# A change to a kernel

A Trainium2 kernel in raw Bass. Each change is traced through the code before it is run; then its result is given, and at the end why.

## The inputs

From the reference program:

~~~python
kernel_name = 'mk_adj_preln_d1_adj_r2_d8f14c'
_drawn_inputs = setup_inputs
def setup_inputs(seed: int=0):
    np.random.seed(seed)
    _w = jnp.asarray
    def _rec_inputs():
        import jax
        import jax.numpy as jnp
        _gk = jax.random.key(seed)
        x = -0.0005207 + 1.001 * jax.random.normal(jax.random.fold_in(_gk, 1), (4096, 128), jnp.float32)
        _a = jax.random.bernoulli(jax.random.fold_in(_gk, 2), 0.000488281, (4096, 4096))
        _a = jnp.logical_or(_a, jnp.swapaxes(_a, -1, -2))
        _a = jnp.logical_or(_a, jnp.eye(4096, dtype=bool))
        adj = _a.astype(jnp.int32)
        return (x, adj)
    x, adj = _rec_inputs()
    def _L0_gnn_setup():
        import jax, jax.numpy as jnp
        import numpy as np
        N = 4096
        D_IN = 128
        D_OUT = 128
        NEG_INF = -9000000000000000.0
        key = jax.random.key(seed)
        k1, k2, k3, k4 = jax.random.split(key, 4)
        node_features = jax.random.normal(k1, (N, D_IN), dtype=jnp.float32)
        adjacency_matrix = jax.random.randint(k2, (N, N), 0, 2, dtype=jnp.int32)
        W = jax.random.normal(k3, (D_OUT, D_IN), dtype=jnp.float32) / np.sqrt(D_IN)
        b_W = jnp.zeros((D_OUT,), dtype=jnp.float32)
        a_vec = jax.random.normal(k4, (2 * D_OUT,), dtype=jnp.float32) / np.sqrt(2 * D_OUT)
        b_a = jnp.zeros((1,), dtype=jnp.float32)
        return {'node_features': node_features, 'adjacency_matrix': adjacency_matrix, 'W': W, 'b_W': b_W, 'a_vec': a_vec, 'b_a': b_a}
    _L0_gnn_all = _L0_gnn_setup()
    _L0_gnn_in = {k: v for k, v in _L0_gnn_all.items() if k in ('W', 'b_W', 'a_vec', 'b_a')}
    del _L0_gnn_all
    return {'x': x, 'adj': adj, 'L0_gnn_W': _L0_gnn_in['W'], 'L0_gnn_b_W': _L0_gnn_in['b_W'], 'L0_gnn_a_vec': _L0_gnn_in['a_vec'], 'L0_gnn_b_a': _L0_gnn_in['b_a']}
def setup_inputs(seed=0):
    import zlib
    import numpy as np
    out = dict(_drawn_inputs(seed))
    spreads = {'L0_gnn_b_W': (0.0, 0.1)}
    factors = {}
    for name, (base, spread) in spreads.items():
        noise = np.random.default_rng([zlib.crc32(name.encode()), seed]).standard_normal(out[name].shape)
        drawn = base * np.exp(spread * noise) if base else spread * noise
        out[name] = jnp.asarray(drawn.astype(out[name].dtype))
    for name, factor in factors.items():
        out[name] = (out[name] * factor).astype(out[name].dtype)
    return out
~~~

## The kernel

This version passes the check below. Parts that the changes do not touch are left out, as marked.

~~~python
import math
from contextlib import ExitStack
import concourse.bass as bass
from concourse import mybir
P = 128
ALU = mybir.AluOpType
ACT = mybir.ActivationFunctionType
F32 = mybir.dt.float32
I32 = mybir.dt.int32
I16 = mybir.dt.int16
BF16 = mybir.dt.bfloat16
F16 = mybir.dt.float16
AX_X = mybir.AxisListType.X
RMAX = bass.bass_isa.ReduceOp.max
LN_EPS = 1e-5
# ... lines 16 to 30 stand in the diff
    S, T, H0, ONE, HC = 0, 1, 2, 2 + DOUT, 3 + DOUT
    CT = 4
    NCH = NT // CT
    GI = 8
    GC = GI * P
    NG = N // GC
    PAIRS = NT // 2
# ... lines 38 to 47 stand in the diff
        def sem(name):
            return ctx.enter_context(nc.semaphore(name))
        adj_sb = sb("adj_sb", [P, HELD, 2 * GC], I32)
        v = sb("v", [P, SLOTS, 2 * GC], BF16)
        cd = sb("cd", [P, 2, SLOTS, 2 * GC], F16)
        q_row = sb("q_row", [P, N], F32)
        U = sb("U", [P, NT, 2 * NF], F16)
        V = sb("V", [P, NT, 2 * NF], F16)
        H = sb("H", [P, NT, HC], F32)
        x_sb = sb("x_sb", [P, NT, DIN], F32)
# ... lines 58 to 61 left out
        Wn = sb("Wn", [P, DIN], F32)
        Wt = sb("Wt", [P, DOUT], F32)
        WT = sb("WT", [P, 2 + DOUT], F32)
        wsq = sb("wsq", [P, 2 + DOUT], F32)
        a_sb = sb("a_sb", [P, 2], F32)
        b_col = sb("b_col", [P, 1], F32)
        b_row = sb("b_row", [P, DOUT], F32)
# ... lines 69 to 71 left out
        ident = sb("ident", [P, P], F32)
# ... lines 73 to 76 left out
        rstd = sb("rstd", [P, 3, NT], F32)
        cc = sb("cc", [P, 2], F32)
        bound = sb("bound", [P, 4], F32)
        kap = sb("kap", [P, 3], F32)
        gg = sb("gg", [P, 4], F32)
# ... lines 82 to 98 stand in the diff
        tie_col = sb("tie_col", [P, 1], F32)
        warm = sb("warm", [P, 1], F32)
        ps = ctx.enter_context(nc.psum_tensor("ps", [P, 8, 512], F32))
        q_dram = nc.dram_tensor("q_dram", [N], F32, kind="Internal").ap()
        Z = xT[:].rearrange("p (g d) -> p g d", d=DIN)
        prod = fin[:, :, :].rearrange("p a b -> p (a b)").rearrange("p (s u j n) -> p s u j n", s=2, u=2, j=CT)
        adj_loaded = [sem(f"adj_loaded{i}") for i in range(HELD)]
        xt_loaded = [sem(f"xt_loaded{i}") for i in range(NCH)]
        x_loaded = [sem(f"x_loaded{i}") for i in range(len(SETS))]
        wn_loaded = sem("wn_loaded")
        wt_loaded = sem("wt_loaded")
        b_loaded = sem("b_loaded")
        ba_loaded = sem("ba_loaded")
        b_row_loaded = sem("b_row_loaded")
        constants_ready = sem("constants_ready")
        ident_ready = sem("ident_ready")
        centre_ready = sem("centre_ready")
# ... lines 116 to 123 left out
        g_ready = sem("g_ready")
        roots_ready = sem("roots_ready")
        cc_ready = sem("cc_ready")
# ... lines 127 to 132 left out
        h_ready = sem("h_ready")
        var_ready = sem("var_ready")
        std_ready = sem("std_ready")
        rstd_ready = sem("rstd_ready")
        scores_ready = sem("scores_ready")
        p_ready = sem("p_ready")
# ... lines 139 to 146 stand in the diff
        t_spread = sem("t_spread")
        t_bounds = sem("t_bounds")
        shift_ready = sem("shift_ready")
        weights_ready = sem("weights_ready")
        scaled_ready = sem("scaled_ready")
        ones_ready = sem("ones_ready")
# ... lines 153 to 157 left out
        exponents_ready = sem("exponents_ready")
        factors_ready = sem("factors_ready")
        gate_ready = sem("gate_ready")
        xb_ready = sem("xb_ready")
# ... lines 162 to 167 left out
        evacuated = sem("evacuated")
# ... lines 169 to 174 left out
        bad_ready = sem("bad_ready")
        flag_ready = sem("flag_ready")
# ... lines 177 to 182 left out
        gen_scores = sem("gen_scores")
        gen_weights = sem("gen_weights")
        gen_turned = sem("gen_turned")
        gen_copied = sem("gen_copied")
        gen_products = sem("gen_products")
        gen_rows = sem("gen_rows")
# ... lines 189 to 195 stand in the diff
            def step(ins):
                count[0] += 1
                ins.then_inc(s, 1)
                eng.wait_ge(s, count[0])
            return step
        with nc.Block() as block:
            @block.sync
            def _(sp):
# ... lines 204 to 216 stand in the diff
                for m in range(NM):
                    group, at = divmod(m, PAIRS)
                    if m >= HELD:
                        sp.wait_ge(v_ready, 2 * (m - HELD) + 2)
                    sp.dma_start(adj_sb[:, m % HELD, :].rearrange("p (a n) -> p a n", a=2),
# ... lines 222 to 229 stand in the diff
                                     ).then_inc(q_rest_loaded, 16)
                    if group >= 1 and at == PAIRS - 4:
                        store(2 * group - 2)
                        store(2 * group - 1)
                store(2 * NG - 2)
                store(2 * NG - 1)
# ... lines 236 to 244 stand in the diff
                        act.wait_ge(h_done, c - 1)
                    nc.scalar.activation(hT[:, (c % 2) * CT * P:(c % 2 + 1) * CT * P], ps[:, c % 2, :],
                                         ACT.Relu).then_inc(relu_ready, 1)
                def take_chunk(c):
                    act.wait_ge(h_done, c + 1)
                    k = 2 + 2 * (c % 2)
                    nc.scalar.activation(
# ... lines 252 to 271 stand in the diff
                        for j in range(CT):
                            g = c * CT + j
                            ins = nc.scalar.activation(prod[:, c % 2, u, j, :], H[:, g, H0:HC], ACT.Copy,
                                                       scale=ewr[:, u, g:g + 1])
                        ins.then_inc(product_ready, 1)
                        act.wait_ge(product_ready, 2 * c + u + 1)
                        nc.scalar.activation(data[:, c * CT:(c + 1) * CT, 0:NF], prod[:, c % 2, u, :, :],
                                             ACT.Copy).then_inc(high, 1)
                def c_part(m):
                    act.wait_ge(v_ready, 2 * m + 2)
                    if m >= SLOTS:
                        act.wait_ge(mm_done, m - SLOTS + 1)
                    nc.scalar.activation(cd[:, 0, m % SLOTS, :], v[:, m % SLOTS, :], ACT.Sigmoid,
                                         bias=tie_col[:, 0:1], scale=STEEP).then_inc(c_ready, 1)
                def evacuate(group, half):
# ... lines 287 to 292 left out
                    for k in range(4 * half, 4 * half + 4):
                        g = GI * group + k
                        ins = nc.scalar.activation(fin[:, k, :], ps[:, k, 0:2 * NF], ACT.Copy, scale=ab[:, 0, g:g + 1])
                        if group < NG - 1:
# ... lines 297 to 343 stand in the diff
                for m in range(EARLY, NM):
                    group, at = divmod(m, PAIRS)
                    if group == 0 and at % 2 == 0 and at // 2 + 1 < NCH:
                        highs(at // 2 + 1)
                    c_part(m)
                    if group >= 1 and at == 1:
                        if group == 1:
                            act.wait_ge(factors_ready, 1)
                        evacuate(group - 1, 0)
                        evacuate(group - 1, 1)
                evacuate(NG - 1, 0)
                evacuate(NG - 1, 1)
            @block.vector
            def _(dve):
                step_ = chained(dve, dve_chain)
                def difference(m, side):
                    group, at = divmod(m, PAIRS)
                    if m == PAIRS and side == 0:
                        dve.wait_ge(q_rest_loaded, 16)
                    if side == 0:
                        dve.wait_ge(adj_loaded[m % HELD], 16 * (m // HELD + 1))
                        if m >= SLOTS + EARLY:
                            dve.wait_ge(c_ready, m - SLOTS - EARLY + 1)
                    nc.vector.scalar_tensor_tensor(v[:, m % SLOTS, side * GC:(side + 1) * GC],
                                                   adj_sb[:, m % HELD, side * GC:(side + 1) * GC],
                                                   pcol[:, 2 * at + side:2 * at + side + 1],
                                                   q_row[:, group * GC:(group + 1) * GC],
                                                   ALU.min, ALU.subtract).then_inc(v_ready, 1)
                def d_part(m):
                    dve.wait_ge(v_ready, 2 * m + 2)
                    if m >= SLOTS:
                        dve.wait_ge(mm_done, m - SLOTS + 1)
                    nc.vector.tensor_scalar(cd[:, 1, m % SLOTS, :], v[:, m % SLOTS, :].bitcast(I16),
                                            float(NOT_CONNECTED), None, ALU.is_lt).then_inc(d_ready, 1)
                def c_early_part(m):
                    dve.wait_ge(v_ready, 2 * m + 2)
                    nc.vector.tensor_scalar(cd[:, 0, m % SLOTS, :], v[:, m % SLOTS, :],
                                            0.0, None, ALU.is_ge).then_inc(c_early, 1)
                def inverse_sums(group, half):
# ... lines 383 to 385 left out
                    nc.vector.reciprocal(rden[:, r], fin[:, 4 * half:4 * half + 4, DOUT]).then_inc(rden_ready, 1)
                def rescale(group, half):
                    r = slice(GI * group + 4 * half, GI * group + 4 * half + 4)
                    dve.wait_ge(rden_ready, 2 * group + half + 1)
                    nc.vector.tensor_scalar(rg[:, r], rden[:, r], gg[:, 2:3], None, ALU.mult).then_inc(rg_ready, 1)
                def sums(half):
                    group = NG - 1
                    for k in range(4 * half, 4 * half + 4):
                        g = GI * group + k
                        dve.wait_ge(evacuated, g + 1)
                        ins = nc.vector.scalar_tensor_tensor(fin[:, k, 0:NF], ps[:, k, 2 * NF:3 * NF], ab[:, 1, g:g + 1],
                                                             fin[:, k, 0:NF], ALU.mult, ALU.add)
                    ins.then_inc(sums_ready, 1)
                def join(half):
                    k = slice(4 * half, 4 * half + 4)
                    dve.wait_ge(sums_ready, half + 1)
                    nc.vector.tensor_tensor(fin[:, k, 0:NF], fin[:, k, 0:NF], fin[:, k, NF:2 * NF],
                                            ALU.add).then_inc(joined, 1)
                def rows(half):
                    group = NG - 1
                    dve.wait_ge(rg_ready, 2 * group + half + 1)
                    dve.wait_ge(xb_ready, NG)
                    for k in range(4 * half, 4 * half + 4):
                        g = GI * group + k
                        ins = nc.vector.scalar_tensor_tensor(Z[:, g, :], fin[:, k, 0:DOUT], rg[:, g:g + 1],
                                                             x_sb[:, g, :], ALU.mult, ALU.add)
                    ins.then_inc(rows_ready, 1)
                def statistics(i):
                    dve.wait_ge(x_loaded[i], 16)
                    for g in range(*SETS[i]):
                        last = nc.vector.bn_stats(stats[:, g, :], x_sb[:, g, :])
                    step_(last)
# ... lines 418 to 432 stand in the diff
                    dve.wait_ge(scores_ready, part + 1)
                    dve.wait_ge(kap_ready, 3)
                    nc.vector.tensor_scalar(qcol[:, r], st[:, r, S], kap[:, 1:2], kap[:, 2:3],
# ... lines 436 to 441 stand in the diff
                        nc.vector.tensor_tensor(data[:, c * CT:(c + 1) * CT, NF:2 * NF], prod[:, c % 2, u, :, :],
                                                data[:, c * CT:(c + 1) * CT, 0:NF], ALU.subtract).then_inc(low, 1)
                step_(nc.vector.memset(ramp[:, 0:1], 0.0))
                for w in (1, 2, 4, 8, 16):
                    step_(nc.vector.tensor_scalar(ramp[:, w:2 * w], ramp[:, 0:w], float(w), None, ALU.add))
                step_(nc.vector.transpose(turned[:], ramp[:]))
                dve.wait_ge(constants_ready, 3)
                for k in range(0, P, 32):
                    ins = nc.vector.tensor_tensor(ident[k:k + 32, k:k + 32], ramp[k:k + 32, :], turned[k:k + 32, :],
# ... lines 451 to 453 left out
                nc.vector.tensor_scalar(centre[:], ident[:], -1.0 / DIN, None, ALU.add).then_inc(centre_ready, 1)
                statistics(0)
                dve.wait_ge(norms_summed, 1)
                nc.vector.tensor_reduce(gg[:, 0:1], ps[:, 4, 0:DOUT], AX_X, ALU.max).then_inc(norm_ready, 1)
# ... lines 458 to 460 left out
                nc.vector.tensor_tensor(cc[:, 0:1], cc[:, 1:2], ps[:, 6, 1:2], ALU.add).then_inc(cc_ready, 1)
                statistics(1)
                dve.wait_ge(cc_ready, 1)
                step_(nc.vector.scalar_tensor_tensor(bound[:, 2:3], cc[:, 0:1], -1.0, cc[:, 0:1], ALU.mult, ALU.max))
                dve.wait_ge(roots_ready, 1)
                step_(nc.vector.scalar_tensor_tensor(bound[:, 3:4], bound[:, 0:1], bound[:, 2:3], bound[:, 1:2],
                                                     ALU.add, ALU.max))
                step_(nc.vector.tensor_scalar(bound[:, 3:4], bound[:, 3:4], 1.01 / HALF, 1e-30, ALU.mult, ALU.max))
                nc.vector.reciprocal(kap[:, 0:1], bound[:, 3:4]).then_inc(kap_ready, 1)
                dve.wait_ge(kap_ready, 1)
                nc.vector.tensor_scalar(kap[:, 1:2], kap[:, 0:1], -1.0, None, ALU.mult).then_inc(kap_ready, 1)
                dve.wait_ge(kap_ready, 2)
                nc.vector.tensor_scalar(kap[:, 2:3], cc[:, 0:1], kap[:, 1:2], CENTRE, ALU.mult, ALU.add).then_inc(kap_ready, 1)
                dve.wait_ge(roots_ready, 2)
# ... lines 475 to 516 stand in the diff
                    if group == 0 and at % 2 == 0:
                        lows(at // 2)
                    difference(m, 0)
# ... lines 520 to 531 left out
                for half in range(2):
                    sums(half)
                    join(half)
                    inverse_sums(NG - 1, half)
                    rescale(NG - 1, half)
                    rows(half)
                dve.wait_ge(rows_ready, 2 * NG)
# ... lines 539 to 547 stand in the diff
                nc.gpsimd.memset(zero_col[:], 0.0).then_inc(constants_ready, 1)
                nc.gpsimd.memset(ident[:], 0.0).then_inc(constants_ready, 1)
# ... lines 550 to 552 left out
                def add_rows(group, half):
                    k = slice(4 * half, 4 * half + 4)
                    r = slice(GI * group + 4 * half, GI * group + 4 * half + 4)
                    pool.wait_ge(evacuated, GI * group + 4 * half + 4)
                    step(nc.gpsimd.tensor_tensor(fin[:, k, 0:NF], fin[:, k, 0:NF], fin[:, k, NF:2 * NF], ALU.add))
                    nc.gpsimd.tensor_tensor(fin[:, k, 0:NF], fin[:, k, 0:NF], fd[:, k, :], ALU.add).then_inc(joined, 1)
                    pool.wait_ge(rg_ready, 2 * group + half + 1)
                    step(nc.gpsimd.tensor_tensor(fin[:, k, 0:DOUT], fin[:, k, 0:DOUT],
                                                 rg[:, r].rearrange("p (n a) -> p n a", a=1).to_broadcast([P, 4, DOUT]),
# ... lines 562 to 588 stand in the diff
                def centre_chunk(c):
                    pe.wait_ge(xt_loaded[c], 16)
                    if c >= 2:
                        pe.wait_ge(relu_ready, c - 1)
                    nc.tensor.matmul(ps[:, c % 2, :], centre[:], xT[:, c * CT * P:(c + 1) * CT * P],
                                     start=True, stop=True).then_inc(centred, 1)
                def h_chunk(c):
# ... lines 596 to 601 stand in the diff
                        last = nc.tensor.matmul(ps[:, 2 + 2 * (c % 2) + j // 2, at:at + 2 + DOUT],
                                                hT[:, tile * P:(tile + 1) * P], WT[:], start=(j % 2 == 0),
                                                stop=(j % 2 == 1), skip_group_check=True)
                    last.then_inc(h_done, 1)
                def products(m, half):
                    group, at = divmod(m, PAIRS)
                    for side in range(2):
                        jt = 2 * at + side
                        for k in range(4 * half, 4 * half + 4):
# ... lines 611 to 614 left out
                            for part in range(2):
                                last = nc.tensor.matmul(ps[:, k, 2 * NF:3 * NF], d, V[:, jt, part * NF:(part + 1) * NF],
                                                        start=False, stop=(jt == NT - 1), skip_group_check=True)
                    return last
                def masks(m):
                    if m < EARLY:
                        pe.wait_ge(c_early, m + 1)
                    else:
                        pe.wait_ge(c_ready, m - EARLY + 1)
                    pe.wait_ge(d_ready, m + 1)
# ... lines 625 to 643 stand in the diff
                        pe.wait_ge(norm_ready, 1)
# ... lines 645 to 651 stand in the diff
                        for g in range(GI):
                            last = nc.tensor.matmul(ps[:, 6 + g // CT, (g % CT) * P:(g % CT + 1) * P],
# ... lines 654 to 670 stand in the diff
                    if group >= 1:
                        pe.wait_ge(evacuated, GI * (group - 1) + 4)
# ... lines 673 to 675 left out
                    if group >= 1:
                        pe.wait_ge(evacuated, GI * group)
# ... lines 678 to 686 left out
                    products(last + 1, 0).then_inc(acc_done, 1)
                    products(last, 1).then_inc(mm_done, 1)
                    products(last + 1, 1).then_inc(mm_done, 1)
        with nc.Block() as block:
            flat = adj_sb[:, :, :].rearrange("p a n -> p (a n)")
            conn = flat[:, 0:N]
            score = flat[:, N:2 * N].bitcast(F32)
            masks_flat = cd[:, :, :, :].rearrange("p b a n -> p (b a n)")
            keep = masks_flat[:, 0:2 * N].bitcast(F32)
# ... lines 696 to 710 left out
            def _(dve):
                with dve.If(needed(dve) > 0):
                    for g in range(NT):
                        nc.vector.tensor_scalar(H[:, g, H0:ONE], H[:, g, H0:ONE], rstd[:, 1, g:g + 1], None,
                                                ALU.mult).then_inc(gen_h, 1)
                    for g in range(NT):
                        if g >= 1:
                            dve.wait_ge(gen_spread, g)
                        nc.vector.tensor_scalar(diag[:], ident[:], st[:, g, T:T + 1], None, ALU.mult).then_inc(gen_diag, 1)
                        dve.wait_ge(gen_spread, g + 1)
                        nc.vector.tensor_copy(t_row[:, g * P:(g + 1) * P], ps[:, 0, 0:P]).then_inc(gen_t, 1)
                    dve.wait_ge(gen_t, NT)
                    with dve.Fori(0, NT) as g:
                        g1 = bass.ds(g, 1)
                        done = [0]
                        def step(ins):
                            done[0] += 1
                            ins.then_inc(gen_dve, 1)
                            dve.wait_ge(gen_dve, g * STEPS + done[0])
                        dve.wait_ge(gen_adj, g * 16 + 16)
                        step(nc.vector.tensor_scalar(score, t_row, st[:, g1, S], cc[:, 0:1], ALU.add, ALU.add))
                        step(nc.vector.scalar_tensor_tensor(score, score, SLOPE, score, ALU.mult, ALU.max))
                        step(nc.vector.tensor_scalar(keep, conn, 0.0, None, ALU.is_gt))
# ... lines 734 to 740 stand in the diff
                                                       x_sb[:, g1, :], ALU.mult, ALU.add).then_inc(gen_rows, 1)
                        assert done[0] == STEPS
            @block.scalar
            def _(act):
# ... lines 745 to 751 stand in the diff
                            nc.scalar.activation(pT[:, 0:512], ps[:, 0, :], ACT.Copy).then_inc(gen_copied, 1)
                            act.wait_ge(gen_products, g * (NT // 4) + q + 1)
            @block.tensor
            def _(pe):
                with pe.If(needed(pe) > 0):
                    pe.wait_ge(gen_h, NT)
                    for g in range(NT):
# ... lines 759 to 761 left out
                        nc.tensor.matmul(ps[:, 0, 0:P], ones[:], diag[:], start=True, stop=True).then_inc(gen_spread, 1)
# ... lines 763 to 778 left out
def kernel(**inputs):
    import numpy as np
# ... lines 781 to 783 left out
    arrays, aps = {}, {}
    for name in _INS:
# ... lines 786 to 796 stand in the diff
~~~

## The check

Each version is built for the chip and then run in the instruction-level simulator with its race detector on. The run must end, and the outputs must be finite and agree with the reference within bounds. A version can fail by a data race, a semaphore race, a deadlock, NaN or inf, wrong values, a read of memory that it has not written, or a refusal by the build. The simulator fills memory that was never written with NaN and refuses most reads of bytes that still belong to an earlier tile. The race detector takes semaphore waits and drains, with what follows from them, as order. Queue order serves between TensorE's matmuls and transposes, except in the row-tile case below; on another engine it does not order a compute instruction's write after an earlier compute instruction's read, whatever the distance. It also counts as data races, when nothing orders them, two engines on one PSUM bank and 32-partition quadrant, reads included; two matmuls from different row tiles of one tiling mode into one bank and quadrant; and two Pool instructions in which different Q7 cores both read or both write the same 16 partitions, the cores being counted from each operand's start partition. A wait on an engine's compute instruction covers its earlier compute instructions. Most reads of SBUF or PSUM bytes last written under another tensor's name are refused, padding included.

## Change 1, to the kernel above

~~~diff
--- before.py
+++ after.py
@@ -16,15 +16,16 @@
 SLOPE = 0.2
 NEG_INF = -9e15
 SHIFT = 13 * math.log(2.0)
+SHIFT_MAX = 1.9
 SPREAD_MAX = 8.0
 CENTRE = 0.75
 HALF = 0.2
 NOT_CONNECTED = 0xBEF3 - 0x10000
 STEEP = 2.0 ** 30
 TIE = 32.0
-def gat_layer_kernel(nc, x, x_t, adj, adj_t, W, W_t, b_W, a_pairs, b_a, out):
-    N, DIN = x.shape
-    DOUT = W.shape[0]
+def gat_layer_kernel(nc, x_p, x_t, adj, adj_t, W, W_t, b_W, a_pairs, b_a, out):
+    DOUT, DIN = W.shape
+    N = adj.shape[0]
     assert DIN == P and DOUT == P and N % P == 0
     NT = N // P
     NF = DOUT + 1
@@ -38,10 +39,11 @@
     NM = NG * PAIRS
     HELD = 4
     SLOTS = 4
-    EARLY = 2
+    EARLY = 4
     STEPS = 7
     SETS = ((0, 4), (4, 8), (8, 16), (16, 24), (24, 32))
     PARTS = ((0, GI), (GI, NT))
+    LAST_SET = (1, 4)
     with ExitStack() as ctx:
         def sb(name, shape, dt):
             return ctx.enter_context(nc.sbuf_tensor(name, shape, dt))
@@ -82,17 +84,16 @@
         st = sb("st", [P, NT, 2], F32)
         pcol = sb("pcol", [P, NT], F32)
         qcol = sb("qcol", [P, NT], F32)
-        qT = sb("qT", [NT, P], F32)
         zz = sb("zz", [P, 3, NT], F32)
         ab = sb("ab", [P, 2, NT], F32)
         ew = sb("ew", [P, 2, NT], F32)
         ewr = sb("ewr", [P, 2, NT], F32)
-        tt = sb("tt", [P, 8], F32)
-        tx = sb("tx", [P, 2], F32)
+        tt = sb("tt", [P, 10], F32)
+        tx = sb("tx", [P, 3], F32)
         den = sb("den", [P, NT], F32)
         rg = sb("rg", [P, NT], F32)
         rden = sb("rden", [P, NT], F32)
-        bad = sb("bad", [P, NT + 3], F32)
+        bad = sb("bad", [P, NT + 4], F32)
         flag = sb("flag", [P, 1], I32)
         eps_col = sb("eps_col", [P, 1], F32)
         zero_col = sb("zero_col", [P, 1], F32)
@@ -139,8 +140,6 @@
         q_ready = sem("q_ready")
         rows_spread = sem("rows_spread")
         q_row_ready = sem("q_row_ready")
-        q_swapped = sem("q_swapped")
-        q_turned = sem("q_turned")
         q_kept = sem("q_kept")
         q_rest_loaded = sem("q_rest_loaded")
         t_limits = sem("t_limits")
@@ -189,7 +188,7 @@
         gen_stored = sem("gen_stored")
         adj_v = adj.rearrange("(g p) n -> p g n", p=P)
         adjt_v = adj_t.rearrange("(g p) n -> p g n", p=P)
-        x_v = x.rearrange("(g p) d -> p g d", p=P)
+        x_v = x_p.rearrange("p (g d) -> p g d", d=DIN)
         out_v = out.rearrange("(g p) d -> p g d", p=P)
         def chained(eng, s):
             count = [0]
@@ -204,13 +203,22 @@
                 def load_xt(c):
                     r = slice(c * CT * P, (c + 1) * CT * P)
                     sp.dma_start(xT[:, r], x_t[:, r]).then_inc(xt_loaded[c], 16)
+                def load_x(i):
+                    r = slice(*SETS[i])
+                    sp.dma_start(x_sb[:, r, :], x_v[:, r, :]).then_inc(x_loaded[i], 16)
                 load_xt(0)
-                sp.dma_start(Wn[:], W).then_inc(wn_loaded, 16)
-                sp.dma_start(a_sb[:], a_pairs).then_inc(wn_loaded, 16)
+                load_x(0)
                 load_xt(1)
-                sp.dma_start(Wt[:], W_t).then_inc(wt_loaded, 16)
-                for c in range(2, NCH):
-                    load_xt(c)
+                load_x(1)
+                load_xt(2)
+                load_xt(3)
+                load_x(2)
+                load_xt(4)
+                load_xt(5)
+                load_x(3)
+                load_xt(6)
+                load_xt(7)
+                load_x(4)
                 def store(r):
                     sp.wait_ge(rows_ready, r + 1)
                     sp.dma_start(out_v[:, 4 * r:4 * r + 4, :], Z[:, 4 * r:4 * r + 4, :]).then_inc(stored, 16)
@@ -222,8 +230,11 @@
                                  adjt_v[:, 2 * at:2 * at + 2, group * GC:(group + 1) * GC]
                                  ).then_inc(adj_loaded[m % HELD], 16)
                     if m == HELD:
-                        sp.wait_ge(q_turned, 1)
-                        sp.dma_start(q_dram.rearrange("(g p) -> g p", p=P), qT[:]).then_inc(q_kept, 16)
+                        sp.wait_ge(q_ready, 2)
+                        sp.dma_start(q_dram.rearrange("(g p) -> p g", p=P)[:, GI:NT], qcol[:, GI:NT],
+                                     allow_slow_non_contiguous=True).then_inc(q_kept, 16)
+                        sp.dma_start(b_row[:], b_W.rearrange("(a n) -> a n", a=1).to_broadcast([P, DOUT])
+                                     ).then_inc(b_row_loaded, 16)
                     if m == HELD + 3:
                         sp.wait_ge(q_kept, 16)
                         sp.dma_start(q_row[:, GC:N], q_dram[GC:N].rearrange("(a n) -> a n", a=1).to_broadcast([P, N - GC])
@@ -236,9 +247,6 @@
                 sp.wait_ge(stored, 16 * 2 * NG)
             @block.scalar
             def _(act):
-                def load_x(i):
-                    r = slice(*SETS[i])
-                    act.dma_start(x_sb[:, r, :], x_v[:, r, :]).then_inc(x_loaded[i], 16)
                 def relu_chunk(c):
                     act.wait_ge(centred, c + 1)
                     if c >= 2:
@@ -252,20 +260,27 @@
                         H[:, c * CT:(c + 1) * CT, 0:2 + DOUT].rearrange("p (k a) n -> p k a n", k=2),
                         ps[:, k:k + 2, 0:2 * (2 + DOUT)].rearrange("p k (a n) -> p k a n", a=2),
                         ACT.Copy).then_inc(h_ready, 1)
-                def std(i):
-                    r = slice(*SETS[i])
-                    act.wait_ge(var_ready, i + 1)
+                def std(part):
+                    r = slice(*PARTS[part])
+                    act.wait_ge(var_ready, LAST_SET[part] + 1)
                     nc.scalar.activation(rstd[:, 0, r], mv[:, r, 1], ACT.Sqrt, bias=eps_col[:, 0:1]).then_inc(std_ready, 1)
                 def spread_rows():
                     act.wait_ge(rows_spread, 1)
                     for k in range(2):
                         nc.scalar.activation(q_row[:, k * 512:(k + 1) * 512], ps[:, 6 + k, :],
                                              ACT.Copy).then_inc(q_row_ready, 1)
+                def weights(part):
+                    r = slice(*PARTS[part])
+                    act.wait_ge(scores_ready, part + 1)
+                    if part == 0:
+                        act.wait_ge(shift_ready, 1)
+                    nc.scalar.activation(ew[:, 0, r], st[:, r, T], ACT.Exp, bias=tt[:, 4:5])
+                    nc.scalar.activation(ew[:, 1, r], st[:, r, T], ACT.Exp, bias=tt[:, 5:6],
+                                         scale=SLOPE).then_inc(weights_ready, 1)
                 def highs(c):
-                    if c == 0:
-                        act.wait_ge(scaled_ready, 1)
-                        act.wait_ge(ones_ready, 1)
-                        act.wait_ge(h_ready, NCH)
+                    act.wait_ge(scaled_ready, 1 if c < GI // CT else 2)
+                    act.wait_ge(ones_ready, 1 if c < GI // CT else 2)
+                    act.wait_ge(h_ready, c + 1)
                     for u, data, high, low in ((0, U, u_high, u_low), (1, V, v_high, v_low)):
                         if c >= 2:
                             act.wait_ge(low, c - 1)
@@ -297,47 +312,40 @@
                             ins = nc.scalar.activation(fd[:, k, :], ps[:, k, 2 * NF:3 * NF], ACT.Copy,
                                                        scale=ab[:, 1, g:g + 1])
                         ins.then_inc(evacuated, 1)
-                load_x(0)
+                act.dma_start(Wn[:], W).then_inc(wn_loaded, 16)
+                act.dma_start(a_sb[:], a_pairs).then_inc(wn_loaded, 16)
+                act.dma_start(Wt[:], W_t).then_inc(wt_loaded, 16)
                 act.dma_start(b_col[:], b_W.rearrange("(p a) -> p a", a=1)).then_inc(b_loaded, 16)
                 act.dma_start(ba_row[:], b_a.rearrange("(a n) -> a n", a=1).to_broadcast([P, 1])).then_inc(ba_loaded, 16)
-                for i in range(1, len(SETS)):
-                    load_x(i)
-                act.dma_start(b_row[:], b_W.rearrange("(a n) -> a n", a=1).to_broadcast([P, DOUT])).then_inc(b_row_loaded, 16)
                 act.wait_ge(constants_ready, 1)
                 nc.scalar.activation(warm[:], zero_col[:], ACT.Sqrt)
                 act.wait_ge(wt_loaded, 16)
                 nc.scalar.activation(wsq[:, 2:2 + DOUT], Wt[:], ACT.Square).then_inc(squares_ready, 1)
                 nc.scalar.activation(WT[:, 2:2 + DOUT], Wt[:], ACT.Copy).then_inc(wT_ready, 1)
+                relu_chunk(0)
                 act.wait_ge(wa_done, 1)
                 nc.scalar.activation(WT[:, 0:2], ps[:, 5, 0:2], ACT.Copy).then_inc(wa_ready, 1)
                 nc.scalar.activation(wsq[:, 0:2], ps[:, 5, 0:2], ACT.Square).then_inc(wa_ready, 1)
-                relu_chunk(0)
+                relu_chunk(1)
                 act.wait_ge(wa_summed, 1)
                 nc.scalar.activation(bound[:, 0:2], ps[:, 7, 0:2], ACT.Sqrt, scale=1.02 * DIN).then_inc(roots_ready, 1)
                 act.wait_ge(norm_ready, 1)
                 nc.scalar.activation(gg[:, 1:2], gg[:, 0:1], ACT.Sqrt, scale=1.02 * DIN).then_inc(roots_ready, 1)
+                std(0)
+                nc.scalar.activation(warm[:], zero_col[:], ACT.Exp)
                 for c in range(NCH):
-                    if c + 1 < NCH:
+                    if c >= 1 and c + 1 < NCH:
                         relu_chunk(c + 1)
                     take_chunk(c)
-                    if c == 0:
-                        std(0)
-                    if c == 1:
+                    if c == 3:
+                        spread_rows()
+                        weights(0)
+                    if c == 4:
+                        highs(0)
+                    if c == 6:
                         std(1)
-                    if c == 3:
-                        std(2)
-                    if c == 5:
-                        std(3)
-                        spread_rows()
-                std(4)
-                nc.scalar.activation(warm[:], zero_col[:], ACT.Exp)
-                act.wait_ge(shift_ready, 1)
-                nc.scalar.activation(ew[:, 0, :], st[:, :, T], ACT.Exp, bias=tt[:, 4:5])
-                nc.scalar.activation(ew[:, 1, :], st[:, :, T], ACT.Exp, bias=tt[:, 5:6],
-                                     scale=SLOPE).then_inc(weights_ready, 1)
-                act.wait_ge(q_swapped, 1)
-                nc.scalar.activation(qT[:], ps[0:NT, 2, 0:P], ACT.Copy).then_inc(q_turned, 1)
-                highs(0)
+                        nc.scalar.activation(warm[:], zero_col[:], ACT.Exp)
+                weights(1)
                 act.wait_ge(exponents_ready, 1)
                 nc.scalar.activation(ab[:], zz[:, 1:3, :], ACT.Exp).then_inc(factors_ready, 1)
                 highs(1)
@@ -418,15 +426,18 @@
                     for g in range(*SETS[i]):
                         last = nc.vector.bn_aggr(mv[:, g, :], stats[:, g, :])
                     last.then_inc(var_ready, 1)
-                def inverse(i):
-                    r = slice(*SETS[i])
-                    dve.wait_ge(std_ready, i + 1)
+                def inverse(part):
+                    r = slice(*PARTS[part])
+                    dve.wait_ge(std_ready, part + 1)
                     nc.vector.reciprocal(rstd[:, 1, r], rstd[:, 0, r]).then_inc(rstd_ready, 1)
+                    dve.wait_ge(rstd_ready, part + 1)
+                    dve.wait_ge(g_ready, 1)
+                    step_(nc.vector.tensor_scalar(rstd[:, 2, r], rstd[:, 1, r], gg[:, 3:4], None, ALU.mult))
                 def scores(part):
                     r = slice(*PARTS[part])
                     n = PARTS[part][1] - PARTS[part][0]
-                    dve.wait_ge(rstd_ready, 2 if part == 0 else len(SETS))
-                    dve.wait_ge(h_ready, 2 if part == 0 else NCH)
+                    dve.wait_ge(h_ready, PARTS[part][1] // CT)
+                    nc.vector.reciprocal(H[:, r, ONE], rstd[:, 2, r]).then_inc(ones_ready, 1)
                     nc.vector.tensor_tensor(st[:, r, :], H[:, r, 0:2],
                                             rstd[:, 1, r].rearrange("p (n a) -> p n a", a=1).to_broadcast([P, n, 2]),
                                             ALU.mult).then_inc(scores_ready, 1)
@@ -436,6 +447,17 @@
                                             ALU.mult, ALU.add).then_inc(q_ready, 1)
                     nc.vector.tensor_scalar(pcol[:, r], st[:, r, T], kap[:, 0:1], CENTRE,
                                             ALU.mult, ALU.add).then_inc(p_ready, 1)
+                def scale_weights(part):
+                    r = slice(*PARTS[part])
+                    n = PARTS[part][1] - PARTS[part][0]
+                    dve.wait_ge(weights_ready, part + 1)
+                    nc.vector.tensor_tensor(ewr[:, :, r], ew[:, :, r], rstd[:, 2:3, r].to_broadcast([P, 2, n]),
+                                            ALU.mult).then_inc(scaled_ready, 1)
+                def early(m):
+                    difference(m, 0)
+                    difference(m, 1)
+                    d_part(m)
+                    c_early_part(m)
                 def lows(c):
                     for u, data, high, low in ((0, U, u_high, u_low), (1, V, v_high, v_low)):
                         dve.wait_ge(high, c + 1)
@@ -475,42 +497,38 @@
                 step_(nc.vector.tensor_scalar(gg[:, 2:3], gg[:, 1:2], 1e-30, None, ALU.max))
                 nc.vector.reciprocal(gg[:, 3:4], gg[:, 2:3]).then_inc(g_ready, 1)
                 inverse(0)
-                inverse(1)
                 statistics(2)
                 scores(0)
-                inverse(2)
+                dve.wait_ge(scores_ready, 1)
+                nc.vector.tensor_reduce(tt[:, 0:1], st[:, 0:GI, T], AX_X, ALU.max).then_inc(t_limits, 1)
                 statistics(3)
-                inverse(3)
-                statistics(4)
-                inverse(4)
-                scores(1)
-                dve.wait_ge(scores_ready, 2)
-                nc.vector.tensor_reduce(tt[:, 0:1], st[:, :, T], AX_X, ALU.max)
-                nc.vector.tensor_reduce(tt[:, 1:2], st[:, :, T], AX_X, ALU.min, negate=True).then_inc(t_limits, 1)
-                dve.wait_ge(g_ready, 1)
-                step_(nc.vector.tensor_scalar(rstd[:, 2, :], rstd[:, 1, :], gg[:, 3:4], None, ALU.mult))
-                nc.vector.reciprocal(H[:, :, ONE], rstd[:, 2, :]).then_inc(ones_ready, 1)
                 dve.wait_ge(t_spread, 1)
-                nc.vector.tensor_reduce(tx[:, 0:1], ps[:, 0, 0:P], AX_X, ALU.max).then_inc(t_bounds, 1)
-                nc.vector.tensor_reduce(tx[:, 1:2], ps[:, 1, 0:P], AX_X, ALU.max).then_inc(t_bounds, 1)
+                nc.vector.tensor_reduce(tx[:, 0:1], ps[:, 5, 0:P], AX_X, ALU.max).then_inc(t_bounds, 1)
                 dve.wait_ge(t_bounds, 1)
                 nc.vector.tensor_scalar(tt[:, 4:5], tx[:, 0:1], -1.0, SHIFT, ALU.mult, ALU.add)
                 nc.vector.tensor_scalar(tt[:, 5:6], tx[:, 0:1], -SLOPE, SHIFT, ALU.mult, ALU.add).then_inc(shift_ready, 1)
+                nc.vector.tensor_tensor(tt[:, 6:7], tx[:, 0:1], cc[:, 0:1], ALU.add).then_inc(t_bounds, 1)
+                statistics(4)
+                scale_weights(0)
+                dve.wait_ge(p_ready, 1)
+                dve.wait_ge(q_row_ready, 2)
+                early(0)
+                lows(0)
+                inverse(1)
+                early(1)
+                scores(1)
+                dve.wait_ge(scores_ready, 2)
+                nc.vector.tensor_reduce(tt[:, 2:3], st[:, :, T], AX_X, ALU.max)
+                nc.vector.tensor_reduce(tt[:, 3:4], st[:, :, T], AX_X, ALU.min, negate=True).then_inc(t_limits, 1)
+                dve.wait_ge(t_bounds, 2)
+                step_(nc.vector.tensor_scalar(zz[:, 0, :], st[:, :, S], tt[:, 6:7], 1.0 - SLOPE, ALU.add, ALU.mult))
+                nc.vector.tensor_scalar(zz[:, 1, :], zz[:, 0, :], 0.0, None, ALU.min)
+                nc.vector.tensor_scalar(zz[:, 2, :], zz[:, 0, :], -1.0, 0.0, ALU.mult, ALU.min).then_inc(exponents_ready, 1)
+                scale_weights(1)
+                early(2)
+                lows(1)
+                early(3)
                 dve.wait_ge(p_ready, 2)
-                dve.wait_ge(q_row_ready, 2)
-                difference(0, 0)
-                dve.wait_ge(weights_ready, 1)
-                nc.vector.tensor_tensor(ewr[:], ew[:], rstd[:, 2:3, :].to_broadcast([P, 2, NT]),
-                                        ALU.mult).then_inc(scaled_ready, 1)
-                difference(0, 1)
-                d_part(0)
-                c_early_part(0)
-                lows(0)
-                for m in range(1, EARLY):
-                    difference(m, 0)
-                    difference(m, 1)
-                    d_part(m)
-                    c_early_part(m)
                 for m in range(EARLY, NM):
                     group, at = divmod(m, PAIRS)
                     past = group - 1
@@ -539,9 +557,9 @@
                 dve.wait_ge(gate_ready, 1)
                 nc.vector.tensor_scalar(bad[:, 0:NT], den[:], 0.0, -1.0, ALU.is_gt, ALU.mult).then_inc(bad_ready, 1)
                 dve.wait_ge(bad_ready, 1)
-                nc.vector.tensor_reduce(bad[:, NT + 1:NT + 2], bad[:, 0:NT + 1], AX_X, ALU.max).then_inc(bad_ready, 1)
+                nc.vector.tensor_reduce(bad[:, NT + 2:NT + 3], bad[:, 0:NT + 2], AX_X, ALU.max).then_inc(bad_ready, 1)
                 dve.wait_ge(bad_ready, 3)
-                nc.vector.tensor_scalar(flag[:], bad[:, NT + 2:NT + 3], 1.0, None, ALU.add).then_inc(flag_ready, 1)
+                nc.vector.tensor_scalar(flag[:], bad[:, NT + 3:NT + 4], 1.0, None, ALU.add).then_inc(flag_ready, 1)
             @block.gpsimd
             def _(pool):
                 step = chained(pool, pool_chain)
@@ -562,27 +580,29 @@
                                                  ALU.mult))
                     pool.wait_ge(xb_ready, group + 1)
                     nc.gpsimd.tensor_tensor(Z[:, r, :], fin[:, k, 0:DOUT], x_sb[:, r, :], ALU.add).then_inc(rows_ready, 1)
-                pool.wait_ge(t_bounds, 2)
-                pool.wait_ge(cc_ready, 1)
-                step(nc.gpsimd.tensor_tensor(tt[:, 6:7], tx[:, 0:1], cc[:, 0:1], ALU.add))
-                step(nc.gpsimd.tensor_scalar(zz[:, 0, :], st[:, :, S], tt[:, 6:7], 1.0 - SLOPE, ALU.add, ALU.mult))
-                nc.gpsimd.tensor_scalar(zz[:, 1, :], zz[:, 0, :], 0.0, None, ALU.min)
-                nc.gpsimd.tensor_scalar(zz[:, 2, :], zz[:, 0, :], -1.0, 0.0, ALU.mult, ALU.min).then_inc(exponents_ready, 1)
-                step(nc.gpsimd.tensor_tensor(tt[:, 7:8], tx[:, 0:1], tx[:, 1:2], ALU.add))
-                nc.gpsimd.tensor_scalar(bad[:, NT:NT + 1], tt[:, 7:8], SPREAD_MAX, -1.0, ALU.is_le,
+                def add_b(group):
+                    r = slice(GI * group, GI * (group + 1))
+                    nc.gpsimd.tensor_tensor(x_sb[:, r, :], x_sb[:, r, :],
+                                            b_row[:].rearrange("p (a n) -> p a n", a=1).to_broadcast([P, GI, DIN]),
+                                            ALU.add).then_inc(xb_ready, 1)
+                pool.wait_ge(t_limits, 2)
+                nc.gpsimd.partition_all_reduce(tx[:, 1:3], tt[:, 2:4], P, RMAX).then_inc(t_limits, 1)
+                pool.wait_ge(t_limits, 3)
+                step(nc.gpsimd.tensor_tensor(tt[:, 8:9], tx[:, 1:2], tx[:, 2:3], ALU.add))
+                step(nc.gpsimd.tensor_tensor(tt[:, 9:10], tx[:, 1:2], tx[:, 0:1], ALU.subtract))
+                nc.gpsimd.tensor_scalar(bad[:, NT:NT + 1], tt[:, 8:9], SPREAD_MAX, -1.0, ALU.is_le, ALU.mult)
+                nc.gpsimd.tensor_scalar(bad[:, NT + 1:NT + 2], tt[:, 9:10], SHIFT_MAX, -1.0, ALU.is_le,
                                         ALU.mult).then_inc(gate_ready, 1)
                 pool.wait_ge(b_row_loaded, 16)
                 pool.wait_ge(var_ready, len(SETS))
-                for q in range(NG):
-                    r = slice(GI * q, GI * (q + 1))
-                    nc.gpsimd.tensor_tensor(x_sb[:, r, :], x_sb[:, r, :],
-                                            b_row[:].rearrange("p (a n) -> p a n", a=1).to_broadcast([P, GI, DIN]),
-                                            ALU.add).then_inc(xb_ready, 1)
+                pool.wait_ge(evacuated, 4)
                 for group in range(NG - 1):
+                    add_b(group)
                     for half in range(2):
                         add_rows(group, half)
+                add_b(NG - 1)
                 pool.wait_ge(bad_ready, 2)
-                nc.gpsimd.partition_all_reduce(bad[:, NT + 2:NT + 3], bad[:, NT + 1:NT + 2], P,
+                nc.gpsimd.partition_all_reduce(bad[:, NT + 3:NT + 4], bad[:, NT + 2:NT + 3], P,
                                                RMAX).then_inc(bad_ready, 1)
             @block.tensor
             def _(pe):
@@ -596,6 +616,8 @@
                     pe.wait_ge(relu_ready, c + 1)
                     if c >= 2:
                         pe.wait_ge(h_ready, c - 1)
+                    if c == 5:
+                        pe.wait_ge(t_bounds, 1)
                     for j in range(CT):
                         at = (j % 2) * (2 + DOUT)
                         tile = (c % 2) * CT + j
@@ -625,19 +647,19 @@
                     if m < PAIRS:
                         pe.wait_ge(u_low, m // 2 + 1)
                         pe.wait_ge(v_low, m // 2 + 1)
+                pe.wait_ge(centre_ready, 1)
+                centre_chunk(0)
                 pe.wait_ge(constants_ready, 3)
                 pe.wait_ge(wn_loaded, 32)
                 nc.tensor.matmul(ps[:, 5, 0:2], Wn[:], a_sb[:], start=True, stop=True).then_inc(wa_done, 1)
                 pe.wait_ge(b_loaded, 16)
                 nc.tensor.matmul(ps[:, 6, 0:2], b_col[:, 0:1].to_broadcast([P, P]), a_sb[:], start=True,
                                  stop=True).then_inc(cc_done, 1)
-                pe.wait_ge(centre_ready, 1)
-                centre_chunk(0)
                 pe.wait_ge(squares_ready, 1)
                 nc.tensor.matmul(ps[:, 4, 0:DOUT], ones[:], wsq[:, 2:2 + DOUT], start=True, stop=True).then_inc(norms_summed, 1)
+                centre_chunk(1)
                 pe.wait_ge(wa_ready, 2)
                 nc.tensor.matmul(ps[:, 7, 0:2], ones[:], wsq[:, 0:2], start=True, stop=True).then_inc(wa_summed, 1)
-                centre_chunk(1)
                 pe.wait_ge(wT_ready, 1)
                 for c in range(NCH):
                     if c == 1:
@@ -645,7 +667,7 @@
                     h_chunk(c)
                     if c + 2 < NCH:
                         centre_chunk(c + 2)
-                    if c == 4:
+                    if c == 3:
                         pe.wait_ge(cc_ready, 1)
                         pe.wait_ge(roots_ready, 1)
                         pe.wait_ge(q_ready, 1)
@@ -654,17 +676,13 @@
                                                     qcol[:, g:g + 1].to_broadcast([P, P]), ident[:],
                                                     start=(g % CT == 0), stop=(g % CT == CT - 1), skip_group_check=True)
                         last.then_inc(rows_spread, 1)
-                pe.wait_ge(t_limits, 1)
-                for k in range(2):
-                    last = nc.tensor.matmul(ps[:, k, 0:P], tt[:, k:k + 1].to_broadcast([P, P]), ident[:],
-                                            start=True, stop=True)
-                last.then_inc(t_spread, 1)
-                pe.wait_ge(q_ready, len(PARTS))
+                        pe.wait_ge(t_limits, 1)
+                        pe.wait_ge(h_ready, c + 1)
+                        nc.tensor.matmul(ps[:, 5, 0:P], tt[:, 0:1].to_broadcast([P, P]), ident[:],
+                                         start=True, stop=True).then_inc(t_spread, 1)
+                pe.wait_ge(t_bounds, 1)
+                pe.wait_ge(q_row_ready, 2)
                 pe.wait_ge(h_ready, NCH)
-                nc.tensor.transpose(ps[0:NT, 2, 0:P], qcol[:], ident[:]).then_inc(q_swapped, 1)
-                pe.wait_ge(t_bounds, 2)
-                pe.wait_ge(q_row_ready, 2)
-                pe.wait_ge(q_turned, 1)
                 for group in range(NG):
                     first, last = group * PAIRS, (group + 1) * PAIRS - 2
                     masks(first)
@@ -734,7 +752,7 @@
                         step(nc.vector.tensor_tensor(score, score, keep, ALU.mult))
                         step(nc.vector.tensor_scalar(keep, keep, -1.0, -NEG_INF, ALU.add, ALU.mult))
                         step(nc.vector.tensor_tensor(score, score, keep, ALU.add))
-                        nc.vector.tensor_reduce(tt[:, 2:3], score, AX_X, ALU.max, negate=True).then_inc(gen_scores, 1)
+                        nc.vector.tensor_reduce(tt[:, 7:8], score, AX_X, ALU.max, negate=True).then_inc(gen_scores, 1)
                         dve.wait_ge(gen_products, g * (NT // 4) + NT // 4)
                         step(nc.vector.reciprocal(rden[:, g1], den[:, g1]))
                         nc.vector.scalar_tensor_tensor(Z[:, g1, :], ps[:, 4:5, 0:DOUT], rden[:, g1],
@@ -745,7 +763,7 @@
                 with act.If(needed(act) > 0):
                     with act.Fori(0, NT) as g:
                         act.wait_ge(gen_scores, g + 1)
-                        nc.scalar.activation(keep, score, ACT.Exp, bias=tt[:, 2:3],
+                        nc.scalar.activation(keep, score, ACT.Exp, bias=tt[:, 7:8],
                                              accum_out=den[:, bass.ds(g, 1)]).then_inc(gen_weights, 1)
                         for q in range(NT // 4):
                             act.wait_ge(gen_turned, g * (NT // 4) + q + 1)
@@ -786,11 +804,12 @@
         arrays[f"in_{name}"] = np.ascontiguousarray(inputs[name])
     for name in ("x", "adj", "L0_gnn_W"):
         arrays[f"in_{name}_t"] = np.ascontiguousarray(np.asarray(inputs[name]).T)
+    arrays["in_x_p"] = np.ascontiguousarray(arrays["in_x"].reshape(-1, P, P).transpose(1, 0, 2)).reshape(P, -1)
     arrays["in_L0_gnn_a_pairs"] = np.ascontiguousarray(np.asarray(inputs["L0_gnn_a_vec"]).reshape(2, -1).T)
     for name, a in arrays.items():
         aps[name] = nc.dram_tensor(name, a.shape, mybir.dt.from_np(a.dtype), kind="ExternalInput").ap()
     out = nc.dram_tensor("out", arrays["in_x"].shape, mybir.dt.float32, kind="ExternalOutput").ap()
-    gat_layer_kernel(nc, aps["in_x"], aps["in_x_t"], aps["in_adj"], aps["in_adj_t"], aps["in_L0_gnn_W"], aps["in_L0_gnn_W_t"],
+    gat_layer_kernel(nc, aps["in_x_p"], aps["in_x_t"], aps["in_adj"], aps["in_adj_t"], aps["in_L0_gnn_W"], aps["in_L0_gnn_W_t"],
                      aps["in_L0_gnn_b_W"], aps["in_L0_gnn_a_pairs"], aps["in_L0_gnn_b_a"], out)
     r = run_bass_kernel_spmd(nc, [arrays], core_ids=[0])
     return r.results[0]["out"]
~~~

### Trace

1. Hunks in order.
- Constants and signature: `SHIFT_MAX` is new, `x` becomes `x_p`, N is taken from `adj`.
- `EARLY` goes from 2 to 4; `LAST_SET = (1, 4)` is new.
- `qT` goes; `tt` has 10 columns, `tx` 3, `bad` NT+4; `q_swapped` and `q_turned` go.
- SP: x loads move here; at m == 4 `qcol[:, GI:NT]` is stored to `q_dram`, and `b_row` is loaded.
- Act: `std` by part, new `weights(part)`, new waits in `highs`, weight loads moved here, main order rewritten.
- DVE: `inverse` by part, `ones_ready` in `scores`, new `scale_weights` and `early`, order rewritten.
- Pool: spread check through `partition_all_reduce`, `add_b` inside the group loop.
- PE: `centre_chunk(0)` first, row spread at c == 3, t spread into bank 5, transpose removed.
- Fallback block: `tt[:, 7:8]` replaces `tt[:, 2:3]`. Host: `in_x_p`.

2. Layout of x. `x_p` is reshaped (32,128,128), transposed (1,0,2) and flattened to [128, 4096]. `x_p.rearrange("p (g d) -> p g d", d=DIN)` gives the former `x_v`. N = `adj.shape[0]` = 4096. This agrees.

3. Removed semaphores. `q_swapped` and `q_turned` lose the transpose, the Act copy, PE's wait and SP's wait together. SP now waits `q_ready` 2, raised by `scores(1)` after it writes `qcol[:, 8:32]`. The store covers `q_dram` 1024 to 4095, and the later load reads `q_dram[GC:N]` after `q_kept` 16. No unwritten DRAM is read. The Trainium skill does not say how the keyword `allow_slow_non_contiguous` is treated by the builder; the pattern itself is 24 single-element runs per partition, far below the descriptor limit of the DMA page.

4. Can SP block at m == 4? It needs `v_ready` 2 and `q_ready` 2. DVE reaches `scores(1)` after `early(0)` and `early(1)`, which use loads m = 0 and 1, issued without waits. `early(2)` and `early(3)` use loads 2 and 3. No cycle here.

5. PE bank 5. `h_chunk(3)` fills banks 4 and 5. The t spread waits `h_ready` 4, hence after `take_chunk(3)`. DVE then reads bank 5 and raises `t_bounds` to 1; `h_chunk(5)`, the next writer, has `if c == 5: pe.wait_ge(t_bounds, 1)`. Bank × quadrant ordering is kept.

6. Act prologue against PE. `relu_chunk(0)` needs `centred` 1, PE's first matmul. `wa_done` follows. `relu_chunk(1)` needs `centred` 2, which PE raises after `squares_ready`, already given. `wa_summed` needs `wa_ready` 2, given. `std(0)` needs `var_ready` 2 from `statistics(1)`. In the loop, c = 3: `relu_chunk(4)` needs `centred` 5, raised after `h_chunk(2)`; `take_chunk(3)` needs `h_done` 4. `spread_rows` needs `q_ready` 1, from `scores(0)` with `h_ready` 2. `weights(0)` needs `shift_ready`, behind t spread, which needs only `h_ready` 4. All are reachable.

7. c = 4: `highs(0)` needs `scaled_ready` 1 (DVE `scale_weights(0)`, after `weights_ready` 1), `ones_ready` 1 and `h_ready` 1. c = 6: `std(1)` needs `var_ready` 5, raised by `statistics(4)`. c = 7: `take_chunk(7)`, then `weights(1)` needs `scores_ready` 2; DVE is at `scores(1)` with `h_ready` 8. Then `exponents_ready`, which DVE raises before it waits `weights_ready` 2. Then `highs(1)`. DVE: `scale_weights(1)`, `early(2)`, `lows(1)`, `early(3)`. This stretch completes.

8. Slots under `EARLY = 4`. `difference(m)` waits `c_ready` from m = 8, for value 1, and `c_ready` 1 is now `c_part(4)`, a reader of slot 0. For m = 4 the earlier readers of slot 0 are `d_part(0)` and `c_early_part(0)` on DVE; `d_part(3)`'s wait for `v_ready` 8 covers them, because difference (3,1) stands later in DVE's queue. PE's `masks` switches at the same constant. No overwrite appears.

9. Does the change of `EARLY` also shift the chunks of `highs`? The Act tail is unchanged: `for m in range(EARLY, NM)` with `if group == 0 and at % 2 == 0 and at // 2 + 1 < NCH: highs(at // 2 + 1)`. Formerly: `highs(0)`, `highs(1)`, then m = 2 gave `highs(2)`, m = 4 `highs(3)`, up to m = 12 `highs(7)`. Now the explicit calls are `highs(0)` at c == 4 and `highs(1)` after the factors; the hunk ends with `highs(1)` directly before the loop, and the next unchanged line is the loop head. The first trip is m = 4, at = 4, so `highs(3)`. No line calls `highs(2)`.

10. Consequence on Act. After `highs(0)` and `highs(1)`, `product_ready` is 4, `u_high` 2, `v_high` 2. In `highs(3)`, u = 0: `act.wait_ge(low, c - 1)` needs `u_low` 2, met by `lows(1)`. `scaled_ready` 2 and `ones_ready` 2 are met. The four products run and raise `product_ready` to 5. Then `act.wait_ge(product_ready, 2 * c + u + 1)` asks for 7. The visible increment is Act's own `ins.then_inc(product_ready, 1)`, and Act is stopped behind its own wait.

11. Consequence on DVE. Its loop at m = 4 has at = 4 and calls `lows(2)`, whose `dve.wait_ge(high, c + 1)` asks `u_high` 3. It stands at 2, since Act stops before the `.then_inc(high, 1)` of `highs(3)`. DVE stops too. PE can do pairs 0 to 3, since `u_low` 2 serves m = 0 to 3, but for m = 4 it needs `u_low` 3 and `d_ready` 5. Pool waits `evacuated`, and SP waits `v_ready` for load 8. Every engine is held for ever.

12. Could another fault come sooner? Pool's `partition_all_reduce(tx[:, 1:3], tt[:, 2:4], ...)` waits `t_limits` 2, which covers both reductions; its own increment to 3 follows that wait, and PE's wait for 1 can be met only by DVE's first. `tx[:, 0:1]` is written by DVE, ordered through the `t_bounds` wait that precedes the later `t_limits`. `pcol` columns 0 to 7 suffice for `early(0)` to `early(3)`, and `p_ready` 2 is waited before m = 4. `ewr` and `H[:, r, ONE]` are written before `highs(0)`, guarded by `scaled_ready` and `ones_ready`. Act's successive writes of `warm` are ordered by the `h_done` chain. None of these shows a fault.

13. Weighing. The skipped chunk 2 is certain on every schedule: the wait for `product_ready` 7 with 5 reachable, and for `u_high` 3 with 2 reachable. Nothing earlier was found to race or read unwritten bytes; the one unsettled point is the builder's view of the strided store. The forecast is that the run stops in group 0 with Act and DVE waiting for ever.

Verdict before the run: it deadlocks (chance of passing: 3 in 100).

### Result

The version deadlocked.

~~~text
DeadlockException: Deadlock detected!
simulate(): machine quiescent with 21 timeline(s) still parked — deadlock:
  core 0 I-1397: parked on SemWait { wait: SyncWait { sync_type: semaphore, id: 175, ant_name: Some("evacuated"), wait_mode: sem_ge_imm, wait_value: Some(4), wait_reg: None }, receive_overhead_ns: 35 }
  core 0 I-1767: parked on SemWait { wait: SyncWait { sync_type: semaphore, id: 171, ant_name: Some("c_ready"), wait_mode: sem_ge_imm, wait_value: Some(1), wait_reg: None }, receive_overhead_ns: 12 }
  core 0 I-325: parked on SemWait { wait: SyncWait { sync_type: semaphore, id: 160, ant_name: Some("product_ready"), wait_mode: sem_ge_imm, wait_value: Some(7), wait_reg: None }, receive_overhead_ns: 8 }
[cut]
~~~

## Trying a fix

Steps 9 and 10 found it: no line calls highs(2), so `product_ready` 7, in the message, is out of Act's reach. The parked `evacuated` 4 is Pool's wait and `c_ready` 1 is PE's in masks(4). The repair supplies chunk 2 once, between highs(1) and the loop.

~~~diff
--- before.py
+++ after.py
@@ -350,4 +350,5 @@
                 nc.scalar.activation(ab[:], zz[:, 1:3, :], ACT.Exp).then_inc(factors_ready, 1)
                 highs(1)
+                highs(2)
                 for m in range(EARLY, NM):
                     group, at = divmod(m, PAIRS)
~~~

highs(2) needs `scaled_ready` 2 and `ones_ready` 2, both raised by DVE before it waits for highs(1), and `u_low` and `v_low` 1 from lows(0), which also free the reused half of prod. It raises `product_ready` to 6 and `u_high` to 3, so highs(3) reaches 7 and lows(2) proceeds. From m = 6 the two loops meet chunk by chunk as before. The risk is a fault later in the run that the deadlock hid, or in left-out lines. Chance of passing: 86 in 100.

The patched version passed the check.

The run confirms that the one added call lets the program end with outputs inside the bounds, and that no fault was hidden behind the deadlock in the simulated run; the patched version was not run on a chip. The patch cures the fault, adds no wait beyond those that `highs` holds for its chunk, and keeps all of the change, `EARLY = 4` included. The hunks were run together; none was run alone.

## Why change 1 failed

A wait whose value is computed from the call's index and counts every earlier call, as `2 * c + u + 1` does, needs every earlier call to have made its increments. The deciding rule is the code's own wait arithmetic. What protected these lines before the change was `EARLY = 2`: the loop's first trip, m = 2, made the call for chunk 2.

A chip would hang as well: the Trainium skill's page "Debugging Trainium Hangs" lists an unsatisfiable set of semaphore waits as a cause.

The trace in hindsight. Step 9 decided it, with the counts of step 10; both hold.

Step 6 leaves `t_limits` 1 out of what the t spread waits for. Step 12's `h_done` chain stands only between the later two writes of `warm`; between the first two Act waits for `wa_summed`, which follows its own `wa_ready`. Step 11 is incomplete: for m = 4 it lists `u_low` 3 and `d_ready` 5, while `masks` waits first for `c_ready` 1, the value the message shows parked.

The result settles the doubt left in steps 3 and 13: the build accepted the strided store with `allow_slow_non_contiguous`, since the simulator ran. Step 11's account of DVE rests on printed lines: at m = 4 the `lows(at // 2)` call is the first after the loop head's bookkeeping.

To carry over. When a constant that sets a loop's first trip changes, list the calls the loop makes on those trips and check that the ones dropped at the start are made elsewhere, above all where a semaphore count is computed from the call's index.
